# A change to a kernel

A Trainium2 kernel in raw Bass. Each change is traced through the code before it is run; then its result is given, and at the end why.

## The inputs

From the reference program:

~~~python
kernel_name = 'mk_perceiver_d1_seqx_r4_9c2898'
~~~

The reference program's inputs, by name, type and shape:

~~~text
x: float32 [16, 64, 1024]
ctx_4096: float32 [16, 1024, 1024]
L0_xattn_x1_scale: float32 [1]
L0_xattn_x1_zp: float32 [1]
L0_xattn_x2_scale: float32 [1]
L0_xattn_x2_zp: float32 [1]
L0_attn_Wqkv: float32 [1024, 1088]
L0_attn_Wo: float32 [1024, 1024]
L0_ffn_weight: float32 [1024, 1024]
L0_ffn_bias: float32 [1024]
L0_ffn_gate_w: float32 [8, 1024]
L0_ffn_in_channel_scale: float32 [8, 1024]
L0_ffn_out_channel_scale: float32 [8, 1024]
~~~

## The kernel

This version passes the check below. Parts that the changes do not touch are left out, as marked.

~~~python
from contextlib import ExitStack
import numpy as np
import concourse.bass as bass
from concourse import mybir
F32 = mybir.dt.float32
F16 = mybir.dt.float16
BF16 = mybir.dt.bfloat16
U8 = mybir.dt.uint8
FP8 = mybir.dt.float8e4
I16 = mybir.dt.int16
I32 = mybir.dt.int32
ALU = mybir.AluOpType
# ... lines 13 to 15 left out
B, S, H = 16, 64, 1024
# ... lines 17 to 19 left out
KT = H // P
# ... lines 21 to 26 left out
ITEMS = 8
# ... lines 28 to 30 left out
XBUFS = 4
# ... lines 32 to 69 left out
        self.e, self.sem, self.n = e, sem, 0
# ... lines 71 to 83 left out
def at_least(e, sem, value):
    if value > 0:
        e.wait_ge(sem, value)
def build(nc, x, context, wqkv, wo, w_t, bias, quant_in, small_in, scales_in, out):
    ctx = ExitStack()
    with ctx:
        def sb(name, shape, dt):
            return ctx.enter_context(nc.sbuf_tensor(name, shape, dt))
        def sem(name):
            return ctx.enter_context(nc.semaphore(name))
# ... lines 94 to 124 left out
        X = [sb(f"X{k}", [P, H], F32) for k in range(XBUFS)]
# ... lines 126 to 153 left out
        R = ctx.enter_context(nc.psum_tensor("R", [P, 4, HALF], F32))
# ... lines 155 to 162 left out
        s_x = [sem(f"s_x{k}") for k in range(2)]
# ... lines 164 to 166 left out
        s_prep = sem("s_prep")
# ... lines 168 to 176 left out
        s_T0 = sem("s_T0")
        s_aT = sem("s_aT")
        s_x1 = sem("s_x1sum")
        s_xl1 = sem("s_xl1")
        s_T1 = sem("s_T1")
        s_t1hi = sem("s_t1hi")
        s_kv = sem("s_kv")
        s_qT = sem("s_qT")
        s_k = sem("s_k")
        s_vhi = sem("s_vhi")
        s_v = sem("s_v")
        s_Tk = sem("s_Tk")
        s_khi = sem("s_khi")
        s_qhi = sem("s_qhi")
        s_qlo = sem("s_qlo")
        s_sc = sem("s_sc")
        s_stt = sem("s_stt")
        s_mx = sem("s_mx")
        s_sub = [sem(f"s_sub{b}") for b in range(2)]
        s_exp = sem("s_exp")
        s_PT = sem("s_PT")
        s_pthi = sem("s_pthi")
        s_pv = sem("s_pv")
# ... lines 200 to 205 stand in the diff
        s_x2b = sem("s_x2b")
        s_T2 = sem("s_T2")
        s_rl = sem("s_rl")
        s_nmx = sem("s_nmx")
        s_rexp = sem("s_rexp")
        s_rst = sem("s_rst")
        s_rT = sem("s_rT")
        s_is = sem("s_is")
        s_xs = sem("s_xs")
        s_xshi = sem("s_xshi")
        s_os = sem("s_os")
        s_ose = sem("s_ose")
        s_ffn = sem("s_ffn")
        s_fe = sem("s_fe")
        s_y = sem("s_y")
        s_xslo = sem("s_xslo")
        s_end = sem("s_end")
        s_free = [sem(f"s_free{k}") for k in range(2)]
        s_dve = sem("s_dve")
        s_step = sem("s_step")
        s_pool = sem("s_pool")
        x_v = x.rearrange("b s h -> (b s) h").rearrange("(t p) h -> t p h", p=P)
        out_v = out.rearrange("b s h -> (b s) h").rearrange("(t p) h -> t p h", p=P)
# ... lines 229 to 234 left out
        def weight_uses(kind):
            return uses(1, ITEMS - 1) + {"wo": 1, "ffn": 2}[kind]
        def weight_piece(k):
            return ring[:, k, :].rearrange("p (k n) -> p k n", k=2)
        def piece(t, h, b):
            return t * 4 + 2 * h + b
# ... lines 241 to 250 left out
        def subtract_max(e, t, h, b):
            e.wait_ge(s_mx, piece(t, h, b) + 1)
            e.tensor_tensor(by_head(h, b), by_head(h, b), to_heads(h, b), ALU.subtract)\
                .then_inc(s_sub[b], 1)
        def attT_half(part, h):
            return attT[part][:, 4 * h:4 * h + 4, :].rearrange("p g (b t) -> p b g t", b=2)
        scales_raw = [X[2 + k][0:4 * E, :] for k in range(2)]
# ... lines 258 to 265 left out
        last_rows = (slice(0, 2), slice(2, 4), slice(4, KT))
        def last_scales(c):
            return R[:, 3, :] if c == 2 else T[:, Step(TILES).bank(f"is{c}"), 0:HALF // 2]
        block = ctx.enter_context(nc.Block())
        @block.sync
        def _(e):
            def load_piece(slot, use, dst, src):
                at_least(e, s_rf[slot], use)
                e.dma_start(dst, src).then_inc(s_ld[slot], 16)
            def load_context(t, first, count):
                for c in range(first, first + count):
                    pair, b = divmod(c, 2)
                    src = ctx_v[t * 2 + b:t * 2 + b + 1, :, 2 * pair:2 * pair + 2, :]
                    load_piece(c % RING, uses(t, c),
                               ring[:, c % RING, :].rearrange("p (k n) -> p k n", k=2),
                               src.rearrange("o p k n -> (o p) k n"))
            def turn_over(t):
                e.wait_ge(s_a, t + 1)
                at_least(e, s_ctx, t * 4)
                e.dma_start_transpose(out=aT[:, :, :], in_=a16[:, :]).then_inc(s_aT, 16)
            e.dma_start(quant[:, :], quant_in).then_inc(s_quant, 16)
            def loads(t):
                load_context(t, 0, 4)
# ... lines 289 to 297 stand in the diff
                    for k in range(2):
                        e.dma_start(scales_raw[k], scales_in[:, k, :]).then_inc(s_scales, 16)
                load_context(t, 6, 2)
                if t > 3:
                    turn_over(t)
            loads(0)
# ... lines 304 to 318 stand in the diff
                e.dma_start(out_v[t, :, cols], X[t % XBUFS][:, cols]).then_inc(s_out, 16)
            e.wait_ge(s_y, (TILES - 1) * 2)
            store(TILES - 2, slice(0, H))
            for n in range(2):
                e.wait_ge(s_y, (TILES - 1) * 2 + n + 1)
                store(TILES - 1, last_cols[n])
            e.wait_ge(s_end, 1)
            store(TILES - 1, last_cols[2])
            e.wait_ge(s_out, 16 * (TILES + 2))
        dq = 1.0 / (C_W * C_LN)
        @block.gpsimd
        def _(e):
            chain = Chain(e, s_pool)
            link = chain.link
            e.memset(rs[:, 3:4], 0.0).then_inc(s_warm, 1)
            e.memset(bfill[:, BRING * H // 2:], BASE_PAIR).then_inc(s_fill, 1)
            for m in (ident, ident_h):
                link(e.memset(m[:, :], 0.0))
                link(e.affine_select(out=m[:, :], in_=m[:, :], compare_op=ALU.not_equal,
                                     fill=1.0, base=0, pattern=[[-1, P]], channel_multiplier=1))
            for hi, lo in vbd:
                link(e.memset(hi[:, :, :], 0.0))
                link(e.memset(lo[:, :, :], 0.0))
# ... lines 342 to 344 left out
            def inv_std(k, t):
                e.wait_ge(s_st[k], t + 1)
                link(e.tensor_tensor(rstd[k][:, 0:1], mv[k][:, 1:2], consts[:, 1:2], ALU.add))
                e.tensor_tensor(rstd[k][:, 1:2], rstd[k][:, 0:1], consts[:, 0:1], ALU.pow)\
                    .then_inc(s_rstd[k], 1)
            def with_row_sum(t):
                e.wait_ge(s_row, t + 1)
                x_t = X[t % XBUFS]
                e.tensor_tensor(x_t[:, :], x_t[:, :], rowsum[:, 1:2].broadcast_to([P, H]), ALU.add)\
                    .then_inc(s_xc, 1)
            def with_bias(m):
                if m == 0:
                    e.wait_ge(s_bias, 16)
                e.wait_ge(s_xl2, m + 1 + (m == TILES - 1))
                x_m = X[m % XBUFS]
                e.tensor_tensor(x_m[:, :], x_m[:, :], bias_sb[:, :], ALU.add).then_inc(s_x2b, 1)
            def total(t, n):
                cols, x_t = slice(n * HALF, (n + 1) * HALF), X[t % XBUFS]
                e.wait_ge(s_fe, t * 2 + n + 1)
                if n == 0:
                    e.wait_ge(s_x2b, t + 1)
                e.tensor_tensor(x_t[:, cols], x_t[:, cols], XL[:, cols], ALU.add).then_inc(s_y, 1)
            def normalize(t, h, b):
                e.wait_ge(s_rcp, piece(t, h, b) + 1)
                e.tensor_tensor(by_head(h, b), by_head(h, b), to_heads(h, b), ALU.mult).then_inc(s_nrm, 1)
            def entry():
                inv_std(0, 0)
                with_row_sum(0)
                inv_std(0, 1)
                with_row_sum(1)
            def step_0(s):
                inv_std(1, 0)
# ... lines 377 to 383 stand in the diff
                normalize(0, 0, 1)
# ... lines 385 to 401 stand in the diff
                total(0, 0)
                total(0, 1)
            def opening(s):
                m = s.i - 1
                subtract_max(e, m, 1, 1)
                normalize(m, 1, 0)
                normalize(m, 1, 1)
                with_bias(s.i - 2)
                total(s.i - 2, 0)
                inv_std(1, s.i)
                if s.next:
                    inv_std(0, s.i + 1)
                total(s.i - 2, 1)
            def burst(s):
                if not s.is_step(2):
                    inv_std(2, s.i - 1)
                if s.next:
                    with_row_sum(s.i + 1)
                subtract_max(e, s.i, 0, 1)
                normalize(s.i, 0, 0)
                normalize(s.i, 0, 1)
            def tail(s, last):
                t = TILES - 1
                subtract_max(e, t, 1, 1)
                normalize(t, 1, 0)
                normalize(t, 1, 1)
                with_bias(t - 1)
                total(t - 1, 0)
                inv_std(2, t)
                with_bias(t)
                total(t - 1, 1)
                x_t = X[t % XBUFS]
# ... lines 434 to 439 left out
        def _(e):
            def hi_part(dst, src, scale, done):
                e.activation(dst, src, ACT.Identity, scale=scale).then_inc(done, 1)
            def load_x(t):
                if t < XBUFS:
                    e.wait_ge(s_prep, 3)
                else:
                    e.wait_ge(s_out, 16 * (t - XBUFS + 1))
                e.dma_start(X[t % XBUFS][:, :], x_v[t]).then_inc(s_x[t % 2], 16)
            def conv(t, c):
                slot, use = c % RING, uses(t, c)
                e.wait_ge(s_ld[slot], (use + 1) * 16)
                before = (t - 1) * 4 + 4 if c < 2 else (t - 1) * 4 + c // 2 + 1
                at_least(e, s_ctx, before if c < BRING else t * 4 + 1)
                e.activation(b8[:, c % BRING, :], ring[:, slot, :], ACT.Identity, scale=qR2,
                             bias=qZ2).then_inc(s_rf[slot], 1)
# ... lines 456 to 467 left out
                e.activation(sgn[:, 2 * k:2 * k + 2, :], weight_piece(k), ACT.Sign, scale=1.0,
                             saturate=False).then_inc(s_rf[k], 1)
            def exp(t, h, b):
                e.wait_ge(s_sub[b], t * 2 + h + 1)
                e.activation(heads(h, b), heads(h, b), ACT.Exp).then_inc(s_exp, 1)
            def outscale_copy(s):
                t = s.i - 2
                e.wait_ge(s_os, t + 1)
                e.wait_ge(s_T2, t * 2 + 2)
                if t == TILES - 1:
                    e.wait_ge(s_y, t * 2)
                e.activation(XL[:, :], R[:, 0:2, :].rearrange("p a n -> p (a n)"), ACT.Identity)\
                    .then_inc(s_ose, 1)
            def store(s):
                t = s.i - 2
                e.wait_ge(s_y, t * 2 + 2)
                e.dma_start(out_v[t:t + 1].rearrange("o p h -> (o p) h"), X[t % XBUFS][:, :])\
                    .then_inc(s_out, 16)
            def pt_hi(s, h, b):
                n = piece(s.i - 1, h, b)
                e.wait_ge(s_PT, n + 1)
                at_least(e, s_pv, n - 1)
                hi_part(PT[0][:, b, :], T[:, s.bank(f"PT{h}{b}"), :], 1.0, s_pthi)
# ... lines 491 to 497 stand in the diff
            def t1_hi(s, c):
                e.wait_ge(s_T1, s.i * 2 + c + 1)
                if c == 0:
                    at_least(e, s_qT, s.i * 2)
                hi_part(T16[0][:, 4 * c:4 * c + 4, :].rearrange("p k t -> p (k t)"),
                        T[:, s.bank(f"T1{c}"), :], C_LN, s_t1hi)
            def k_copy(s):
                e.wait_ge(s_kv, s.i + 1)
                at_least(e, s_Tk, s.i)
                e.activation(k_sb[:, :].rearrange("p (r d) -> p r d", r=4),
                             C[:, 0, 0:D].unsqueeze(1).broadcast_to([P, 4, D]), ACT.Identity,
                             scale=dq).then_inc(s_k, 1)
            def v_copy(s):
                e.wait_ge(s_kv, s.i + 1)
                at_least(e, s_pv, (s.i - 1) * 4)
                hi, _ = vbd[s.i % 2]
                for b in range(2):
                    for h in range(2):
                        last = e.activation(hi[h * S:(h + 1) * S, b, h * D:(h + 1) * D],
                                            C[b * S:(b + 1) * S, 0, D:2 * D], ACT.Identity, scale=dq)
                last.then_inc(s_vhi, 1)
            def t2_copy(s, c):
# ... lines 520 to 523 left out
            def q_hi(s, c):
                e.wait_ge(s_qT, s.i * 2 + c + 1)
                at_least(e, s_sc, s.i * 2)
                hi_part(qT[0][:, :, 4 * c:4 * c + 4, :].rearrange("p b g t -> p b (g t)"),
                        query_to(s.i, c).rearrange("p (b q) -> p b q", b=2), dq, s_qhi)
            def k_hi(s):
# ... lines 530 to 532 left out
                at_least(e, s_sc, s.i * 2)
# ... lines 534 to 538 left out
            def t0_copy(s):
                bank = s.bank("T0")
                e.wait_ge(s_T0, s.i + 2)
                at_least(e, s_ctx, s.i * 4 + 4)
                e.activation(aT[:, :, :].rearrange("p k t -> p (k t)"), T[:, bank, :].bitcast(F16),
                             ACT.Identity).then_inc(s_free[bank], 1)
            def router_exp(s):
                m = s.i - 1
                e.wait_ge(s_nmx, m + 1)
                e.activation(rt[:, E:2 * E], rl[:, 0:E], ACT.Exp, bias=rs[:, 0:1]).then_inc(s_rexp, 1)
            def rt_copy(s):
                m = s.i - 1
                e.wait_ge(s_rT, m + 1)
                at_least(e, s_os, m)
                hi_part(rT[:, :], T[0:4 * E, s.bank("rT"), :].bitcast(F16)[:, 0:P], 1.0,
                        s_free[s.bank("rT")])
            def xs_hi(s, c):
                m = s.i - 1
                e.wait_ge(s_xs, m * 2 + c + 1)
                if c == 0:
                    at_least(e, s_ffn, m * 2)
                hi_part(XS[0][:, 4 * c:4 * c + 4, :], ln2T[:, 4 * c:4 * c + 4, :], 1.0, s_xshi)
            e.dma_start(X[0][:, :], x_v[0]).then_inc(s_x[0], 16)
# ... lines 562 to 565 left out
            e.wait_ge(s_prep, 1)
            def entry():
                conv(0, 0)
                conv(0, 1)
                conv(0, 2)
                t0_copy(Step(-1))
                conv(0, 3)
                conv(0, 4)
                conv(0, 5)
            def step_0(s):
                conv(0, 6)
                wqkv_hi(0, 2)
                t0_copy(s)
                wqkv_hi(2, 2)
                t1_hi(s, 0)
                t1_hi(s, 1)
                wqkv_hi(4, 4)
                for c in range(3):
                    conv(1, c)
                k_copy(s)
                q_hi(s, 0)
                k_hi(s)
                q_hi(s, 1)
                v_copy(s)
                conv(1, 4)
# ... lines 591 to 603 stand in the diff
                wo_hi(1)
                k_copy(s)
                v_copy(s)
                o_hi(s, 0)
                wo_hi(2)
                k_hi(s)
                wo_hi(3)
                pt_hi(s, 1, 0)
                pt_hi(s, 1, 1)
                sign(0)
                q_hi(s, 0)
                o_hi(s, 1)
                sign(1)
                q_hi(s, 1)
                load_x(3)
                sign(2)
# ... lines 620 to 644 stand in the diff
                conv(3, 0)
                outscale_copy(ahead)
                conv(3, 1)
                t1_hi(ahead, 0)
                t1_hi(ahead, 1)
                conv(3, 2)
            def opening(s):
                m = s.i - 1
                if s.next:
                    load_x(s.i + 1)
                conv(s.i, 7)
                exp(m, 1, 0)
                pt_hi(s, 0, 0)
                pt_hi(s, 0, 1)
                exp(m, 1, 1)
                o_hi(s, 0)
                outscale_copy(s)
                if s.next:
                    conv(s.i + 1, 0)
                    conv(s.i + 1, 1)
                pt_hi(s, 1, 0)
                pt_hi(s, 1, 1)
                if s.next:
                    conv(s.i + 1, 2)
                o_hi(s, 1)
                t1_hi(s, 0)
                t1_hi(s, 1)
                if s.next:
                    conv(s.i + 1, 3)
                store(s)
            def burst(s):
                if s.next and not s.is_step(2):
                    conv(s.i + 1, 4)
# ... lines 678 to 680 left out
                if s.is_step(2):
                    store(s)
                    conv(s.i + 1, 3)
                elif s.next:
                    conv(s.i + 1, 5)
# ... lines 686 to 688 left out
                if s.is_step(2):
                    conv(s.i + 1, 4)
                router_exp(s)
                rt_copy(s)
                if s.is_step(2):
                    conv(s.i + 1, 5)
                exp(s.i, 0, 0)
# ... lines 696 to 698 left out
                exp(s.i, 0, 1)
                if s.next:
                    conv(s.i + 1, 6)
            def tail(s, last):
                t = TILES - 1
                exp(t, 1, 0)
                pt_hi(s, 0, 0)
                pt_hi(s, 0, 1)
                exp(t, 1, 1)
                outscale_copy(s)
                o_hi(s, 0)
                pt_hi(s, 1, 0)
                pt_hi(s, 1, 1)
                o_hi(s, 1)
                t2_copy(s, 0)
                t2_copy(s, 1)
                router_exp(s)
                rt_copy(s)
# ... lines 717 to 723 left out
        def _(e):
# ... lines 725 to 736 left out
            e.tensor_tensor(qS12, qS1, qS2, ALU.mult).then_inc(s_prep, 1)
            e.wait_ge(s_prep, 1)
# ... lines 739 to 749 left out
            e.tensor_copy(zfrac[:, 2, :], qT2.broadcast_to([P, S])).then_inc(s_prep, 1)
            e.wait_ge(s_prep, 2)
# ... lines 752 to 755 left out
            def wo_lo(k):
                e.wait_ge(s_whi, KT + k + 1)
                hi, lo = (w[:, 2 * k:2 * k + 2, :] for w in Wo)
                lo_part(lo, weight_piece(k), hi, C_W, s_rf[k])
# ... lines 760 to 767 left out
            def scales_by_part(k):
# ... lines 769 to 771 left out
                part, raw = scales[:, k, :], scales_raw[k]
                link(e.tensor_copy(part, raw))
                link(e.tensor_scalar(part, part, sign_sb, None, ALU.mult))
                last = e.scalar_tensor_tensor(part, raw, lower_sb, part, ALU.mult, ALU.add)
                if k == 0:
                    link(last)
                else:
                    last.then_inc(s_prep, 1)
            def conv(t, c):
                e.wait_ge(s_ld[c % RING], (uses(t, c) + 1) * 16)
                e.wait_ge(s_ctx, t * 4 + 1 if c >= BRING else (t - 1) * 4 + c // 2 + 1)
                e.tensor_scalar(b8[:, c % BRING, :], ring[:, c % RING, :], qR2, qZ2, ALU.mult, ALU.add)\
                    .then_inc(s_rf[c % RING], 1)
            def half_stats(k, src, h):
                link(e.bn_stats(st[k][:, h, :], src[:, h * HALF:(h + 1) * HALF]))
            def stats(k, src, halves=(0, 1)):
                for h in halves:
                    half_stats(k, src, h)
                e.sem_inc(s_step, 1)
                e.bn_aggr(mv[k][:, :], st[k][:, :, :].rearrange("p a s -> p (a s)")).then_inc(s_st[k], 1)
            def norm(k, t, dst, src, ins_done):
                e.wait_ge(s_rstd[k], t + 1)
                ins = e.tensor_scalar(dst[:, :], src[:, :], mv[k][:, 0:1], rstd[k][:, 1:2],
# ... lines 795 to 801 stand in the diff
                at_least(e, s_T0, min(t, 2))
                at_least(e, s_aT, 16 * (t - 2))
                link(e.tensor_scalar(aq, tok[:, :], qR1, qZ1, ALU.mult, ALU.add))
            def norm0_quant(t):
                link(e.tensor_scalar(aq, aq, 0.0, 255.0, ALU.max, ALU.min))
                at_least(e, s_xc, t)
                e.tensor_scalar(a16[:, :], aq, qZi, None, ALU.subtract, ALU.add,
                                accum_out=rowsum[:, 0:1]).then_inc(s_a, 1)
                e.wait_ge(s_a, t + 1)
                e.tensor_scalar(rowsum[:, 1:2], rowsum[:, 0:1], qKf, qC, ALU.add, ALU.mult)\
                    .then_inc(s_row, 1)
            def x_in(t):
                return X[t % XBUFS]
            def stats0(t):
                e.wait_ge(s_x[t % 2], 16 * (t // 2 + 1))
                stats(0, x_in(t))
            def x1(s):
                src = X[s.i % XBUFS]
                e.wait_ge(s_ctx, s.i * 4 + 4)
                e.wait_ge(s_xc, s.i + 1)
                e.scalar_tensor_tensor(src[:, :], C[:, :, :].rearrange("p a n -> p (a n)"), qS12,
                                       src[:, :], ALU.mult, ALU.add).then_inc(s_x1, 1)
                e.wait_ge(s_x1, s.i + 1)
                stats(1, src)
            def norm1(s):
                at_least(e, s_T1, s.i * 2)
                norm(1, s.i, tok, X[s.i % XBUFS], lambda ins: ins.then_inc(s_xl1, 1))
# ... lines 829 to 858 left out
            def scores_in(t, h, b):
                e.wait_ge(s_sc, t * 2 + h + 1)
                if piece(t, h, b) == 0:
                    e.wait_ge(s_alibi, 1)
                at_least(e, s_PT, piece(t - 1, h, b) + 1)
                rows, bias_rows = (r.rearrange("p (r c) -> p r c", r=2)
                                   for r in (heads(h, b), alibi_sb[:, h * HALF:(h + 1) * HALF]))
                e.scalar_tensor_tensor(rows, scores_to(t, h)[:, :, b * 256:(b + 1) * 256], SCALE, bias_rows,
                                       ALU.mult, ALU.add).then_inc(s_stt, 1)
            def row_max(t, h, b):
                e.wait_ge(s_stt, piece(t, h, b) + 1)
                e.tensor_reduce(of_heads(h, b), by_head(h, b), AX.X, ALU.max).then_inc(s_mx, 1)
            def row_sum(t, h, b):
                e.wait_ge(s_exp, piece(t, h, b) + 1)
                link(e.tensor_reduce(of_heads(h, b), by_head(h, b), AX.X, ALU.add))
                e.reciprocal(of_heads(h, b), of_heads(h, b)).then_inc(s_rcp, 1)
            def pt_lo(s, h, b):
                bank = s.bank(f"PT{h}{b}")
                e.wait_ge(s_pthi, piece(s.i - 1, h, b) + 1)
# ... lines 878 to 887 left out
            def x2(s, n):
                m = s.i - 1
                x_m = X[m % XBUFS]
                e.wait_ge(s_wo, m * 2 + n + 1)
                cols = slice(n * HALF, (n + 1) * HALF)
                e.scalar_tensor_tensor(x_m[:, cols], project_to(m, n), 1.0 / (C_W * C_ATT), x_m[:, cols],
                                       ALU.mult, ALU.add).then_inc(s_x2, 1)
                e.wait_ge(s_x2, m * 2 + n + 1)
                if n == 0:
                    half_stats(2, x_m, 0)
                else:
                    stats(2, x_m, (1,))
            def last_norm2(m):
                e.wait_ge(s_T1, TILES * 2)
                e.wait_ge(s_rstd[2], m + 1)
                for n in range(2):
                    cols = slice(n * HALF, (n + 1) * HALF)
                    e.tensor_scalar(tok[:, cols], X[m % XBUFS][:, cols], mv[2][:, 0:1],
                                    rstd[2][:, 1:2], ALU.subtract, ALU.mult).then_inc(s_xl2, 1)
            def norm2(s):
                m = s.i - 1
                at_least(e, s_y, (s.i - 1) * 2)
                norm(2, m, XL, X[m % XBUFS], lambda ins: ins.then_inc(s_xl2, 1))
            def router_max(s):
# ... lines 912 to 915 left out
                e.tensor_reduce(rs[:, 0:1], rl[:, 0:E], AX.X, ALU.max, negate=True).then_inc(s_nmx, 1)
            def router_probs(s):
                m = s.i - 1
                e.wait_ge(s_rexp, m + 1)
                link(e.tensor_reduce(rs[:, 1:2], rt[:, E:2 * E], AX.X, ALU.add))
                link(e.reciprocal(rs[:, 2:3], rs[:, 1:2]))
                link(e.tensor_scalar(rt[:, 2 * E:3 * E], rt[:, E:2 * E], rs[:, 2:3], None, ALU.mult))
                at_least(e, s_rT, m)
# ... lines 924 to 958 left out
            def softmax_in(t, h):
                scores_in(t, h, 0)
                scores_in(t, h, 1)
                row_max(t, h, 0)
                if t > 1:
                    subtract_max(e, t, h, 0)
                row_max(t, h, 1)
            def entry():
                stats0(0)
                norm0_rows(0)
                norm0_quant(0)
                attention_bias()
                stats0(1)
                norm0_rows(1)
                norm0_quant(1)
                scales_by_part(0)
                conv(0, 7)
                scales_by_part(1)
            def step_0(s):
                x1(s)
                norm1(s)
                wqkv_lo(0, 1)
                t1_lo(s, 0)
                t1_lo(s, 1)
                wqkv_lo(1, 7)
                conv(1, 3)
                q_lo(s, 0)
                k_lo(s)
                q_lo(s, 1)
# ... lines 988 to 998 stand in the diff
                pt_lo(s, 0, 1)
                row_sum(0, 1, 0)
                t1_lo(s, 0)
                t1_lo(s, 1)
                row_sum(0, 1, 1)
# ... lines 1004 to 1027 stand in the diff
                pt_lo(ahead, 1, 0)
                pt_lo(ahead, 1, 1)
                norm2(s)
                o_lo(ahead, 1)
# ... lines 1032 to 1042 stand in the diff
                result(ahead, 0)
                t1_lo(ahead, 0)
                t1_lo(ahead, 1)
                result(ahead, 1)
            def opening(s):
                m = s.i - 1
                row_sum(m, 1, 0)
                pt_lo(s, 0, 0)
                pt_lo(s, 0, 1)
                row_sum(m, 1, 1)
                o_lo(s, 0)
                result(s, 0)
                x1(s)
                if s.next:
                    stats0(s.i + 1)
                pt_lo(s, 1, 0)
                pt_lo(s, 1, 1)
                norm1(s)
                o_lo(s, 1)
                t1_lo(s, 0)
                t1_lo(s, 1)
                result(s, 1)
                x2(s, 0)
                x2(s, 1)
            def burst(s):
# ... lines 1068 to 1070 left out
                if s.next:
                    norm0_rows(s.i + 1)
                    norm0_quant(s.i + 1)
# ... lines 1074 to 1079 left out
                subtract_max(e, s.i, 0, 0)
# ... lines 1081 to 1086 left out
                row_sum(s.i, 0, 0)
                row_sum(s.i, 0, 1)
                softmax_in(s.i, 1)
            def tail(s, last):
                t = TILES - 1
                row_sum(t, 1, 0)
                pt_lo(s, 0, 0)
                pt_lo(s, 0, 1)
                row_sum(t, 1, 1)
# ... lines 1096 to 1100 left out
                x2(s, 0)
                x2(s, 1)
# ... lines 1103 to 1114 left out
                x_t, cols = X[t % XBUFS], last_cols[2]
# ... lines 1116 to 1120 left out
        def _(e):
            e.wait_ge(s_init, 1)
            e.wait_ge(s_prep, 2)
            uneven = e.alloc_register("uneven")
            e.reg_load(uneven, zflag[0:1, 0:1])
            low, high = range(KT // 2), range(KT // 2, KT)
            def k_low(ks):
                return ks[0] == 0
            def bank_for(s, name):
                bank = s.bank(name)
                at_least(e, s_free[bank], s.turn(name))
# ... lines 1132 to 1134 left out
            def split_product(dst, lhs, rhs, first, last):
                e.matmul(dst, lhs[0], rhs[0], start=first, stop=False)
                e.matmul(dst, lhs[0], rhs[1], start=False, stop=False)
                return e.matmul(dst, lhs[1], rhs[0], start=False, stop=last)
            def keep_clock(count, bank=3):
                for _ in range(count):
                    e.matmul(R[:, bank, :], ident_h[:, :], Wqkv[0][:, 0, 0:HALF], start=True, stop=True)
            def t0(s):
                bank = bank_for(s, "T0")
                e.wait_ge(s_a, s.i + 2)
                for k in range(KT):
                    at = slice(k * P, (k + 1) * P)
                    last = e.transpose(T[:, bank, :].bitcast(F16)[:, at], a16[:, at], ident_h[:, :])
                last.then_inc(s_T0, 1)
            def context(t, pair):
                if pair == 0:
                    if t < 2:
                        emptied(Step(t - 1), "T0")
                    else:
                        e.wait_ge(s_aT, 16 * (t - 1))
                    if t == 2:
                        e.wait_ge(s_x2, 2)
                    at_least(e, s_k, t)
# ... lines 1158 to 1164 stand in the diff
                        for b in range(2):
                            ins = e.matmul(C[b * S:(b + 1) * S, n, :], lhs(b),
                                           b16[:, (2 * pair + b) % BRING, k, n * HALF:(n + 1) * HALF],
                                           start=first, stop=last)
                    return ins
                def rows(k):
                    return lambda b: aT[:, 2 * pair + k, b * S:(b + 1) * S]
                products(0, rows(0), pair == 0, False)
                with e.If_ne(uneven, 0):
                    for k in range(2):
                        for part in range(3):
                            products(k, lambda b: zfrac[:, part, :], False, False)
                products(1, rows(1), False, pair == 3).then_inc(s_ctx, 1)
            def transposes(s, name, blocks, done):
                bank = bank_for(s, name)
                for n, src in enumerate(blocks):
                    last = e.transpose(T[:, bank, n * P:(n + 1) * P], src, ident[:, :])
                last.then_inc(done, 1)
            def t1(s):
                e.wait_ge(s_xl1, s.i + 1)
                for c in range(2):
                    transposes(s, f"T1{c}", [tok[:, k * P:(k + 1) * P] for k in range(4 * c, 4 * c + 4)], s_T1)
            def kv(s, ks=range(KT)):
# ... lines 1188 to 1198 left out
            def query(s, n, ks=range(KT)):
                if k_low(ks):
# ... lines 1201 to 1203 left out
                    elif s.i > 1:
# ... lines 1205 to 1221 left out
            def scores(s, h):
# ... lines 1223 to 1227 left out
                elif s.i > 1:
                    e.wait_ge(s_stt, piece(s.i, 0, 1) + 1)
# ... lines 1230 to 1240 left out
            def pt(s, h, b):
                e.wait_ge(s_nrm, piece(s.i - 1, h, b) + 1)
# ... lines 1243 to 1248 left out
                    for x, y in ((0, 0), (0, 1), (1, 0)):
                        for r in range(2):
                            last = e.matmul(T[64 * r:64 * r + 64, bank, b * 256:(b + 1) * 256],
                                            vbd[m % 2][x][:, b, :], PT[y][:, b, r * 256:(r + 1) * 256],
                                            start=x + y == 0, stop=x == 1)
                    last.then_inc(s_pv, 1)
            def project(s, n, ks):
                m = s.i - 1
                if k_low(ks):
                    emptied(s, "O0")
                    if m == 0:
                        e.wait_ge(s_qlo, 3 + n)
                    elif m == 1:
                        e.wait_ge(s_stt, piece(1, 0, 1) + 1)
                    else:
                        e.wait_ge(s_ose, m)
                else:
                    emptied(s, "O1")
                for k in ks:
                    if m == 0 and n == 0:
                        e.wait_ge(s_rf[k // 2], weight_uses("wo") + 1)
                    last = split_product(project_to(m, n), [t[:, k, :] for t in attT],
                                         [w[:, k, n * HALF:(n + 1) * HALF] for w in Wo],
# ... lines 1272 to 1277 stand in the diff
                e.wait_ge(s_xl2, m + 1)
                for c in range(2):
                    if c == 1 and m == TILES - 1:
                        e.wait_ge(s_xl2, m + 2)
                    transposes(s, f"T2{c}", [rows[:, k * P:(k + 1) * P] for k in range(4 * c, 4 * c + 4)],
                               s_T2)
            def router(s):
                bank = bank_for(s, "rl")
                emptied(s, "T20")
                for k in range(KT):
                    if k == KT // 2:
                        emptied(s, "T21")
                    for j in range(P // BLOCK):
                        at = slice(j * BLOCK, (j + 1) * BLOCK)
                        last = e.matmul(T[j * BLOCK:j * BLOCK + E, bank, 0:BLOCK], gate_sb[:, k, :], ln2T[:, k, at],
                                        start=k == 0, stop=k == KT - 1)
                last.then_inc(s_rl, 1)
            def router_t(s):
                bank = bank_for(s, "rT")
                e.wait_ge(s_rst, s.i)
                e.transpose(T[0:4 * E, bank, :].bitcast(F16)[:, 0:P],
                            rstack[:, :, :].rearrange("p a e -> p (a e)"), ident_h[:, :])\
                    .then_inc(s_rT, 1)
            def inscale(s, c):
                bank = bank_for(s, f"is{c}")
                if c == 0:
                    emptied(s, "rT")
                    if s.is_step(1):
                        e.wait_ge(s_prep, 3)
# ... lines 1307 to 1311 left out
            def outscale(s, n):
# ... lines 1313 to 1316 left out
                elif s.i <= TILES:
                    e.wait_ge(s_stt, piece(s.i - 1, 1, 1) + 1)
                elif n == 0:
# ... lines 1320 to 1324 left out
            def ffn(s, n, ks):
                if s.is_step(2) and n == 0 and k_low(ks):
                    e.wait_ge(s_stt, piece(1, 1, 1) + 1)
# ... lines 1328 to 1360 left out
                    last.then_inc(s_ffn, 1)
            def entry():
                t0(Step(-1))
                context(0, 0)
                context(0, 1)
            def step_0(s):
                context(0, 2)
                t0(s)
                context(0, 3)
                e.wait_ge(s_whi, 1)
                keep_clock(9)
                t1(s)
                keep_clock(4)
                for k in range(KT):
                    kv(s, [k])
                    query(s, 0, [k])
                    if k < KT - 2:
                        query(s, 1, [k])
                tk(s)
                query(s, 1, range(KT - 2, KT))
                scores(s, 0)
                scores(s, 1)
                context(1, 0)
# ... lines 1384 to 1395 stand in the diff
                query(s, 0, low[2:])
                tk(s)
                query(s, 0, high[:2])
                pt(s, 1, 0)
                pt(s, 1, 1)
                query(s, 0, high[2:])
                query(s, 1, low)
                pv(s, 1)
                scores(s, 0)
                query(s, 1, high)
# ... lines 1406 to 1416 stand in the diff
                pv(ahead, 1)
                project(ahead, 1, low)
                t2(s)
                context(2, 0)
                router(s)
                project(ahead, 0, high)
                router_t(s)
                context(2, 1)
                inscale(s, 0)
                inscale(s, 1)
                project(ahead, 1, high)
                context(2, 2)
                context(2, 3)
                ffn(ahead, 0, low)
                outscale(ahead, 0)
                outscale(ahead, 1)
                ffn(ahead, 0, high)
                ffn(ahead, 1, low)
                t1(ahead)
                ffn(ahead, 1, high)
            def opening(s):
                context(s.i, 2)
                ffn(s, 0, low)
                pt(s, 0, 0)
                pt(s, 0, 1)
                ffn(s, 0, high)
# ... lines 1443 to 1447 left out
                project(s, 0, low)
                pt(s, 1, 0)
                pt(s, 1, 1)
                project(s, 1, low)
                pv(s, 1)
                ffn(s, 1, high)
                t1(s)
                project(s, 0, high)
                project(s, 1, high)
            def burst(s):
# ... lines 1458 to 1461 left out
                query(s, 0, high[:1])
                t2(s)
                query(s, 0, high[1:])
# ... lines 1465 to 1469 left out
                query(s, 1, high[:1])
                inscale(s, 0)
                inscale(s, 1)
                query(s, 1, high[1:])
# ... lines 1474 to 1479 left out
            def tail(s, last):
                ffn(s, 0, low[2:])
                pt(s, 0, 0)
                ffn(s, 0, high[:1])
                pt(s, 0, 1)
                ffn(s, 0, high[1:])
# ... lines 1486 to 1490 left out
                project(s, 0, low)
                pt(s, 1, 0)
                pt(s, 1, 1)
                project(s, 1, low)
                pv(s, 1)
                ffn(s, 1, high[:2])
                project(s, 0, high)
                project(s, 1, high)
                ffn(s, 1, high[2:3])
                keep_clock(15)
                t2(s)
                router(s)
                ffn(s, 1, high[3:])
                keep_clock(6)
                router_t(s)
                keep_clock(2)
# ... lines 1507 to 1510 left out
                keep_clock(3, bank=2)
# ... lines 1512 to 1546 left out
~~~

## The check

Each version is built for the chip and then run in the instruction-level simulator with its race detector on. The run must end, and the outputs must be finite and agree with the reference within bounds. A version can fail by a data race, a semaphore race, a deadlock, NaN or inf, wrong values, a read of memory that it has not written, or a refusal by the build. The simulator fills memory that was never written with NaN and refuses most reads of bytes that still belong to an earlier tile.

## Change 1, to the kernel above

~~~diff
--- before.py
+++ after.py
@@ -200,6 +200,7 @@
         s_rcp = sem("s_rcp")
         s_nrm = sem("s_nrm")
         s_ohi = sem("s_ohi")
+        s_wolow = sem("s_wolow")
         s_wo = sem("s_wo")
         s_x2 = sem("s_x2sum")
         s_xl2 = sem("s_xl2")
@@ -289,9 +290,6 @@
                 if t == 0:
                     e.dma_start(X[1][:, :], x_v[1]).then_inc(s_x[1], 16)
                 load_context(t, 4, 2)
-                if t == 1:
-                    e.wait_ge(s_prep, 3)
-                    e.dma_start(X[2][:, :], x_v[2]).then_inc(s_x[0], 16)
                 if t == 3:
                     turn_over(t)
                 if t == 0:
@@ -304,15 +302,17 @@
             for k in range(KT):
                 e.dma_start(wqkv_raw[k], wqkv_v[:, k, :]).then_inc(s_lw[k], 16)
             loads(1)
+            e.wait_ge(s_prep, 3)
+            e.dma_start(X[2][:, :], x_v[2]).then_inc(s_x[0], 16)
             for k in range(KT // 2):
                 load_piece(k, weight_uses("wo"), weight_piece(k), wo_v[:, 2 * k:2 * k + 2, :])
             for k in range(KT // 2):
                 load_piece(k, weight_uses("ffn"), weight_piece(k), wt_v[:, 2 * k:2 * k + 2, :])
-            load_context(2, 0, 2)
-            turn_over(2)
+            load_context(2, 0, 4)
             e.dma_start(bias_sb[:, :], bias.rearrange("(o n) -> o n", o=1).broadcast_to([P, H]))\
                 .then_inc(s_bias, 16)
-            load_context(2, 2, ITEMS - 2)
+            turn_over(2)
+            load_context(2, 4, ITEMS - 4)
             for t in range(3, TILES):
                 loads(t)
             def store(t, cols):
@@ -377,7 +377,6 @@
                 subtract_max(e, 0, 0, 0)
                 subtract_max(e, 0, 0, 1)
             def step_1(s, ahead):
-                inv_std(0, 2)
                 subtract_max(e, 0, 1, 0)
                 subtract_max(e, 0, 1, 1)
                 normalize(0, 0, 0)
@@ -385,17 +384,18 @@
                 inv_std(1, 1)
                 normalize(0, 1, 0)
                 normalize(0, 1, 1)
+                inv_std(0, 2)
                 subtract_max(e, 1, 0, 0)
                 subtract_max(e, 1, 0, 1)
+                subtract_max(e, 1, 1, 0)
+                subtract_max(e, 1, 1, 1)
                 normalize(1, 0, 0)
                 normalize(1, 0, 1)
-                subtract_max(e, 1, 1, 0)
-                subtract_max(e, 1, 1, 1)
                 normalize(1, 1, 0)
                 normalize(1, 1, 1)
                 inv_std(2, 0)
+                with_bias(0)
                 with_row_sum(2)
-                with_bias(0)
                 inv_std(0, 3)
                 inv_std(2, 1)
                 inv_std(1, 2)
@@ -491,7 +491,10 @@
             def o_hi(s, h):
                 m = s.i - 1
                 e.wait_ge(s_pv, m * 4 + 2 * h + 2)
-                at_least(e, s_wo, m * 2)
+                if h == 0:
+                    at_least(e, s_wolow, m)
+                else:
+                    at_least(e, s_wo, m * 2)
                 e.activation(attT_half(0, h), T[:, s.bank(f"O{h}"), :]
                              .rearrange("p (b g t) -> p b g t", b=2, t=S),
                              ACT.Identity, scale=C_ATT).then_inc(s_ohi, 1)
@@ -591,13 +594,12 @@
                 conv(1, 5)
             def step_1(s, ahead):
                 exp(0, 0, 0)
+                exp(0, 0, 1)
                 conv(1, 6)
-                exp(0, 0, 1)
-                conv(1, 7)
                 exp(0, 1, 0)
+                exp(0, 1, 1)
                 pt_hi(s, 0, 0)
                 pt_hi(s, 0, 1)
-                exp(0, 1, 1)
                 wo_hi(0)
                 t1_hi(s, 0)
                 t1_hi(s, 1)
@@ -620,25 +622,25 @@
                 exp(1, 0, 0)
                 exp(1, 0, 1)
                 sign(3)
+                exp(1, 1, 0)
+                exp(1, 1, 1)
                 pt_hi(ahead, 0, 0)
                 pt_hi(ahead, 0, 1)
                 conv(2, 0)
-                exp(1, 1, 0)
-                exp(1, 1, 1)
                 o_hi(ahead, 0)
-                conv(2, 1)
                 pt_hi(ahead, 1, 0)
                 pt_hi(ahead, 1, 1)
+                conv(2, 1)
                 conv(2, 2)
+                o_hi(ahead, 1)
                 conv(2, 3)
-                o_hi(ahead, 1)
                 conv(2, 4)
                 t2_copy(s, 0)
                 t2_copy(s, 1)
+                router_exp(s)
                 conv(2, 5)
-                router_exp(s)
+                rt_copy(s)
                 conv(2, 6)
-                rt_copy(s)
                 conv(2, 7)
                 xs_hi(s, 0)
                 xs_hi(s, 1)
@@ -795,7 +797,7 @@
                                       ALU.subtract, ALU.mult)
                 ins_done(ins)
             def norm0_rows(t):
-                at_least(e, s_T1, {0: 0, 1: 0, 2: 2}.get(t, 2 * t))
+                at_least(e, s_T1, 2 * t if t > 1 else 0)
                 e.wait_ge(s_rstd[0], t + 1)
                 link(e.tensor_scalar(tok[:, :], x_in(t)[:, :], mv[0][:, 0:1], rstd[0][:, 1:2],
                                      ALU.subtract, ALU.mult))
@@ -988,11 +990,10 @@
                 v_lo(s)
                 softmax_in(0, 0)
             def step_1(s, ahead):
-                stats0(2)
                 softmax_in(0, 1)
                 row_sum(0, 0, 0)
+                conv(1, 7)
                 row_sum(0, 0, 1)
-                norm0_rows(2)
                 x1(s)
                 pt_lo(s, 0, 0)
                 norm1(s)
@@ -1004,24 +1005,26 @@
                 wo_lo(0)
                 v_lo(s)
                 o_lo(s, 0)
+                stats0(2)
                 k_lo(s)
                 wo_lo(1)
-                wo_lo(2)
                 pt_lo(s, 1, 0)
                 pt_lo(s, 1, 1)
+                wo_lo(2)
                 q_lo(s, 0)
                 wo_lo(3)
                 softmax_in(1, 0)
                 o_lo(s, 1)
                 q_lo(s, 1)
-                norm0_quant(2)
+                softmax_in(1, 1)
                 row_sum(1, 0, 0)
                 row_sum(1, 0, 1)
-                softmax_in(1, 1)
+                norm0_rows(2)
+                row_sum(1, 1, 0)
+                row_sum(1, 1, 1)
                 pt_lo(ahead, 0, 0)
                 pt_lo(ahead, 0, 1)
-                row_sum(1, 1, 0)
-                row_sum(1, 1, 1)
+                norm0_quant(2)
                 o_lo(ahead, 0)
                 x2(s, 0)
                 x2(s, 1)
@@ -1032,11 +1035,11 @@
                 stats0(3)
                 router_max(s)
                 router_probs(s)
+                x2(ahead, 0)
                 xs(s, 0)
                 xs(s, 1)
                 xs_lo(s, 0)
                 xs_lo(s, 1)
-                x2(ahead, 0)
                 x2(ahead, 1)
                 x1(ahead)
                 norm1(ahead)
@@ -1158,7 +1161,7 @@
                     at_least(e, s_v, t)
                 c = 2 * pair + 1
                 e.wait_ge(s_rf[c % RING], uses(t, c) + 1)
-                if (t, c) in ((0, 7), (1, 3)):
+                if (t, c) in ((0, 7), (1, 3), (1, 7)):
                     e.wait_ge(s_rf[(c - 1) % RING], uses(t, c - 1) + 1)
                 def products(k, lhs, first, last):
                     for n in range(2):
@@ -1272,6 +1275,8 @@
                                          k == 0, k == KT - 1)
                 if k == KT - 1:
                     last.then_inc(s_wo, 1)
+                elif n == 1 and k == KT // 2 - 1:
+                    last.then_inc(s_wolow, 1)
             def t2(s):
                 m = s.i - 1
                 rows = tok if m == TILES - 1 else XL
@@ -1384,12 +1389,13 @@
                 context(1, 1)
             def step_1(s, ahead):
                 context(1, 2)
+                keep_clock(10)
                 context(1, 3)
                 pt(s, 0, 0)
                 pt(s, 0, 1)
-                keep_clock(6)
+                keep_clock(12)
                 t1(s)
-                keep_clock(4)
+                keep_clock(5)
                 kv(s)
                 query(s, 0, low[:2])
                 pv(s, 0)
@@ -1406,11 +1412,11 @@
                 project(s, 0, low)
                 scores(s, 1)
                 project(s, 1, low)
+                project(s, 0, high)
                 pt(ahead, 0, 0)
                 pt(ahead, 0, 1)
-                project(s, 0, high)
+                project(s, 1, high)
                 pv(ahead, 0)
-                project(s, 1, high)
                 pt(ahead, 1, 0)
                 pt(ahead, 1, 1)
                 project(ahead, 0, low)
~~~

### Trace

**1. The diff, in order.**
- New semaphore `s_wolow`.
- SP: the `X[2]` load moves after `loads(1)`. `load_context(2, 0, 4)` and the bias load now precede `turn_over(2)`.
- Pool `step_1`: `inv_std(0, 2)` moves later, both `subtract_max(1,1,*)` precede `normalize(1,0,*)`, and `with_bias(0)` precedes `with_row_sum(2)`.
- `o_hi`: half 0 waits on `s_wolow` instead of `s_wo`.
- ACT `step_1`: exps earlier, `conv(1, 7)` removed, `router_exp`/`rt_copy` earlier.
- DVE: the `norm0_rows` wait becomes `2 * t`. `step_1` gains `conv(1, 7)`, and `stats0(2)`, `norm0_*(2)`, `softmax_in(1,1)` and `x2(ahead, 0)` move.
- PE: a `(1, 7)` wait in `context`, the `s_wolow` increment, `keep_clock(10)` new between `context(1, 2)` and `context(1, 3)`, 6→12, 4→5, and `project(s, *, high)` moved around `pt(ahead, 0, *)`.

**2. `X[2]`.** Does it land on scales still being read? `e.wait_ge(s_prep, 3)` moved with the DMA, and `scales_by_part(1)` gives the third increment after reading `scales_raw`. `stats0(2)` waits `s_x[0]` at 32. `loads(1)` ends with c=6,7, which need the convs of (1,2) and (1,3); both run in `step_0`. The load is reachable.

**3. SP order.** `load_context(2, 0, 4)` needs `sign(0..3)`. `sign(3)` follows `exp(1,0,1)` on ACT, and nothing ahead of it needs `turn_over(2)`. `turn_over(2)` needs `s_a` 3 from `norm0_quant(2)`, which follows `pt_lo(ahead, 0, *)`; the matching `pt_hi` precede `conv(2, 0)` on ACT. The first conv that needs a later load is `conv(2, 4)`, after those. No cycle.

**4. `conv(1, 7)` on DVE.** The printed slot arithmetic fits a ring of 4 and `BRING` 6: c=7 is ring slot 3 and b8 slot 1. DVE waits `s_ctx` at 1*4+1 = 5, so pair 0 of t=1 has read slot 1. `context(1, 3)` waits `s_rf[3]` for c=7 and, by the new tuple, `s_rf[2]` for c=6, which is now on the other engine. The next load of slot 3 waits `s_rf[3]`. Closed.

**5. `s_wolow`.** `project(·, 1, low)` follows `project(·, 0, low)` on PE everywhere printed, and k=3 of n=1 increments. The Trainium skill's TensorE page says matmuls complete in program order. At m=1, `o_hi(ahead, 0)` waits 1, so all low reads of `attT` half 0 for m=0 are finished. Half 1 keeps `s_wo`. At the last m the count is m, one per earlier tile. Holds.

**6. Softmax pieces in `step_1`.** DVE runs `softmax_in(1,0)`, `softmax_in(1,1)`, then `row_sum(1,0,*)`. Pool runs four subtracts and then four normalizes; ACT runs exps 4, 5, 6, 7 in piece order. `s_mx`, `s_exp`, `s_rcp` and `s_nrm` are therefore counted in piece order. `scores(s, 1)` on PE sits after `project(s, 0, low)`, which needs `s_qlo` 3, already given by `q_lo(s, 0)`. No visible cycle.

**7. `norm0_rows(2)`.** It now follows `norm1(1)` in DVE order, so tok holds tile 1's rows until both halves of `t1(1)` are transposed. The wait `2 * t` = 4 covers that. `inv_std(0, 2)` needs `stats0(2)`, which sits after `o_lo(s, 0)`; Pool's preceding `normalize(0,1,*)` needs only `row_sum(0,1,*)`, earlier still. Where `aq` lies is left out.

**8. `with_bias(0)` and `x2(ahead, 0)`.** `with_bias(0)` needs `norm2(0)`, which needs `inv_std(2, 0)` just before it on Pool; `x1(ahead)` alone waits for `with_row_sum(2)`, later in DVE order. `x2(ahead, 0)` needs `project(ahead, 0, high)`, before `router_t` and independent of `xs`. `router_exp` needs `router_max`, which precedes it. Reachable.

**9. `keep_clock(10)`.** It runs `e.matmul(R[:, bank, :], ..., start=True, stop=True)` with bank 3 and no wait. Is R bank 3 free there? `step_0` on PE ends with `scores(s, 0)`, `scores(s, 1)`, `context(1, 0)`, `context(1, 1)`. DVE reads the second half's scores only in `softmax_in(0, 1)`, the head of its `step_1`.

**10. Where scores of tile 0 live.** `scores_to` is left out, but uses bound it. A half spans two banks: `scores_to(t, h)[:, :, b * 256:(b + 1) * 256]` with r=2. `context(1, 0)` overwrites C waiting only on T0, `s_k` and `s_v`, never `s_stt`, so tile 0's scores are not in C. T's banks are governed by `s_free` and `bank_for`. That leaves R. The reuse wait on `piece(s.i, 0, 1) + 1` in `scores` stands under `elif s.i > 1`, so for tiles 0 and 1 the halves appear to take separate pairs, all four R banks. Tile 1 agrees: `project` for m=1 waits `s_stt` 6 (half 0), while `ffn` of step 2 waits `s_stt` 8 (half 1). So bank 3 very probably holds scores of tile 0.

**11. Is the read ordered before `keep_clock(10)` by another chain?** The preceding `context(1, 2)` waits `s_rf[1]` for `conv(1, 5)`, an ACT instruction of `step_0` that stands before every exp and waits `s_ctx` 3. `context(1, 0)` also waits `s_v`, and `v_lo` precedes `softmax_in(0, 0)` on DVE. None of these waits follows an `s_stt` increment. The old `keep_clock(6)` stood after `pt(0, 0, 1)`: `s_nrm` 2, from `s_rcp` 2, from `row_sum(0,0,1)`, which follows `softmax_in(0, 1)` on DVE. `keep_clock(12)` still has that chain; `keep_clock(10)` does not. Even `context(1, 3)`, which might supply an order, comes after it.

**12. Consequence.** Ten PE writes to R bank 3 are unordered with DVE's `scores_in` reads of it. The Trainium skill's PSUM page says a TensorE write and a VectorE read of one bank and quadrant at once collide, and that the hardware does not arbitrate. If the writes land first, the scores are also replaced by junk.

**13. The PE `project` moves.** `project(s, 0, high)` needs O1 emptied by `o_lo(s, 1)`, which follows `softmax_in(1,0)`, whose scores come earlier on PE. The T users keep their relative order. Clean.

**14. Weighing.** The semaphore, load and conv moves close. The one fault is `keep_clock(10)` against `softmax_in(0, 1)`, missing an order on every schedule; wrong values would only follow from it. The remaining doubt is the unseen bank map. Forecast: the race detector reports a PSUM conflict on R bank 3 early in `step_1`.

Verdict before the run: it fails with a data race (chance of passing: 13 in 100).

### Result

The version failed with a data race.

~~~text
PsumBankConflict: PSUM bank conflict (core 0): PE WRITE(R) and the earlier DVE READ(R) both use PSUM bank 7, partitions 0-31, and nothing orders them: the earlier instruction is DVE instruction #71 and engine PE is only synchronized with DVE instructions through #65.
Prior Instruction I-1456 : DVE TensorScalarPtr wait:S[s_sc]>=2 out=[dt.float32@Pr_set+1536:[[2048, 128], [1, 512]]] in=[dt.float32@R_set+1280:[[2048, 128], [512, 2], [1, 256]], 0.1767766952966369, dt.float32@alibi_sb_set+512:[[1024, 128], [1, 512]]] op0=AluOpType.mult reverse0=False op1=AluOpType.add reverse1=False apply_transpose=False is_tensor_scalar_addr=False is_scalar_tensor_tensor=True is_tensor_tensor_scan=False negate_second_output=False  update:S[s_stt]++1
Current Instruction I-3159 :  PE Matmult out=[dt.float32@R_set+1536:[[2048, 128], [1, 512]]] in=[dt.float16@Wqkv_hi_set:[[8704, 128], [1, 512]], dt.float16@ident_h_set:[[128, 128], [1, 128]]] start_tensor_calc=True stop_tensor_calc=True tile_size=(128, 128) tile_position=(0, 0) 
~~~

## Trying a fix

Steps 9 to 12 found this: R+1536 is `keep_clock(10)` in bank 3 of R, PSUM bank 7; the DVE read at R+1280 is `scores_in(0, 1, 1)`, instruction #71, beyond PE's #65. A wait for its fourth `s_stt` keeps the clock matmuls where the change put them.

~~~diff
--- before.py
+++ after.py
@@ -1390,4 +1390,5 @@
             def step_1(s, ahead):
                 context(1, 2)
+                e.wait_ge(s_stt, piece(0, 1, 1) + 1)
                 keep_clock(10)
                 context(1, 3)
~~~

`piece(0, 1, 1) + 1` is 4, the count after the last tile 0 score read, so both banks of half 1 are free. `softmax_in(0, 1)` needs only scores that PE issued before `context(1, 0)`, so no cycle arises. The fifth increment needs `scores(1, 0)`, later on PE, so the wait is not raced. A second fault hidden in the moved DVE, ACT or load lines is the main risk. Chance of passing: 87 in 100.

The patched version passed the check.

The run confirms that one wait, ahead of `keep_clock(10)`, clears the race; the patched version was not run on a chip. It cures the fault: count 4 is reached once DVE has read both half 1 pieces of tile 0, and the ten matmuls keep bank and place. It gives up their overlap with those reads. It does not newly hold `context(1, 3)` behind them: that call already waits for `conv(1, 7)`, which DVE queues after `softmax_in(0, 1)`. No other printed place needs the same wait; `keep_clock(12)` stands after `pt(s, 0, 1)`.

## Why change 1 failed

The rule that decides the case comes from the Trainium skill's PSUM page: a TensorE write and a VectorE read of one bank and quadrant at once collide, without arbitration. A chip could get wrong scores or a `PSUM_COLLISION` error (not run). Before the change, `pt(s, 0, 1)` protected the clock matmuls, through its `s_nrm` wait on work that DVE queues after these reads.

The trace in hindsight. The verdict was right; steps 9 to 11 decided it by placing `keep_clock(10)` before any wait that follows `softmax_in(0, 1)`. Step 10 inferred the bank map from waits because `scores_to` is left out, and the message settles that doubt: a start of 1280 with two banks 512 apart reaches R bank 3. Step 12's overwritten scores were not run. Step 10 is also inexact where it says that `context(1, 0)` overwrites C "waiting only on T0, `s_k` and `s_v`": it also runs `e.wait_ge(s_rf[c % RING], uses(t, c) + 1)`, which rests on a conv and not on `s_stt`, so the conclusion about C stands.

Step 8 is false in a side remark: "`x1(ahead)` alone waits for `with_row_sum(2)`". `norm0_quant(3)` also runs `at_least(e, s_xc, t)` with t = 3, the count that `with_row_sum(2)` supplies. It comes later on DVE, so no cycle follows.

Step 4's ring of 4 and `BRING` of 6, and step 13's "emptied", rest on left-out lines. The patched version's run raised none of these doubts.

To carry over. When clock-keeping matmuls are added at an earlier point on PE, find which tensor their dummy bank still holds and which PE wait, before that point, follows the last read of it; the same call later in the queue may be covered only by waits that come between.
